# A change to a kernel

A Trainium2 kernel in raw Bass. Each change is traced through the code before it is run; then its result is given, and at the end why.

## The inputs

From the reference program:

~~~python
kernel_name = 'mk_macaron_d1_jaxref_r8_d0baf5'
~~~

The reference program's inputs, by name, type and shape:

~~~text
L0_attn_x: float32 [4, 1024, 128]
L0_attn_w_q12: float32 [128, 256]
L0_attn_w_k12: float32 [128, 256]
L0_attn_w_v: float32 [128, 128]
L0_attn_lambda_q1: float32 [128]
L0_attn_lambda_k1: float32 [128]
L0_attn_lambda_q2: float32 [128]
L0_attn_lambda_k2: float32 [128]
L0_ffn_Wr: float32 [8, 128]
L0_ffn_br: float32 [8]
L0_ffn_W1: float32 [8, 512, 128]
L0_ffn_b1: float32 [8, 512]
L0_ffn_W2: float32 [8, 128, 512]
L0_ffn_b2: float32 [8, 128]
L0_ffn_gamma: float32 [128]
L0_ffn_beta: float32 [128]
~~~

## The kernel

This version passes the check below. Parts that the changes do not touch are left out, as marked.

~~~python
import concourse.bass as bass
from concourse import mybir
import itertools
from contextlib import ExitStack
F32 = mybir.dt.float32
F32R = mybir.dt.float32r
I32 = mybir.dt.int32
ALU = mybir.AluOpType
ACT = mybir.ActivationFunctionType
AX_X = mybir.AxisListType.X
PE, DVE, ACTE = mybir.EngineType.PE, mybir.EngineType.DVE, mybir.EngineType.Activation
P = 128
# ... lines 13 to 15 left out
    def then(self, ins):
        ins.then_inc(self.sem, 1)
        self.n += 1
        self.eng.wait_ge(self.sem, self.n)
def macaron_kernel(nc, x_in, w_q12, w_k12, w_v, lq1, lk1, lq2, lk2, Wr, br, W1, b1, W2, b2, gamma, beta, out):
    BATCHES, S, D = x_in.shape
    E, F, _ = W1.shape
    TB = S // P
# ... lines 24 to 26 left out
    PAIRS = 2 * TB
    GB = BATCHES // 2
    GN = GB * S
    REGION = GN + P
# ... lines 31 to 34 left out
    EPS = 1e-5
    SCALE = float(D) ** -0.25
    LAMBDA_INIT = 0.8
    OUT_GAIN = (1.0 - LAMBDA_INIT) ** -2
    QG = 4
# ... lines 40 to 44 left out
    with ctx:
        def sb(name, cols, dt=F32, parts=P):
            return ctx.enter_context(nc.sbuf_tensor(name, [parts, cols], dt))
        def sem(name):
            return ctx.enter_context(nc.semaphore(name))
        banks = ctx.enter_context(nc.psum_tensor("banks", [P, 8 * 512], F32))
        def bank(i, a=0, b=512):
            return banks[:, i * 512 + a:i * 512 + b]
# ... lines 53 to 63 left out
        wv = sb("wv", D)
        ident, ones, upper = sb("ident", P), sb("ones", P), sb("upper", P)
        lamv, lamp, lame, nlam = sb("lamv", 4), sb("lamp", 2), sb("lame", 2), sb("nlam", 1)
        nhalf, minus = sb("nhalf", TB), sb("minus", 1)
        st_x, st_r = sb("st_x", TB * 6), sb("st_r", TB * 6)
# ... lines 69 to 84 left out
        shift = sb("shift", 2 * E)
        sidx = sb("sidx", GSLOTS, parts=1)
        block_at = sb("block_at", SLOTS, I32, parts=1)
        row_of = sb("row_of", SLOTS, I32, parts=1)
        padrows = sb("padrows", ROW)
        xn = [sb(f"xn{i}", TB * D) for i in range(2)]
        sum_r = sb("sum_r", TB * D)
        xnTh, xnTl = sb("xnTh", S, F32R), sb("xnTl", S, F32R)
# ... lines 93 to 108 stand in the diff
        zat = [0]
        def lent_z(n):
            zat[0] += n
            return zb[0:1, zat[0] - n:zat[0]]
# ... lines 113 to 133 stand in the diff
            "rows_copied", "tgtT_ps", "tgtT_sb", "logits_ps", "lg_read", "gap_ready", "gap_exp", "cnt_ready",
# ... lines 135 to 141 stand in the diff
        counts_ready = sem("counts_ready")
        found_rows = sem("found_rows")
        cc_ready = sem("cc_ready")
# ... lines 145 to 163 left out
        def staged(T, c, n=1):
            return w1s[:, T % 2 * F + c * P:T % 2 * F + (c + n) * P]
        def hT_at(T, c):
            return bank(2 + 2 * (T % 2) + 2 * c // FC, c % (FC // 2) * P, (c % (FC // 2) + 1) * P)
        def hT_of(T, c):
# ... lines 169 to 176 stand in the diff
        rs, nm = ([t[:, i * TB:(i + 1) * TB] for i in range(LN)] for t in (rss, nms))
        blocks_v = blocks[:, :].rearrange("p (e c) -> p e c", e=E)
        dest_v = dest[:, :].rearrange("p (t k) -> p t k", k=2)
        assert BATCHES == 4
# ... lines 181 to 190 left out
        def expert_offset(eng, s):
            _, values = nc.values_load_multi_w_load_instructions(
# ... lines 193 to 201 left out
        GROUPS = TB // QG
# ... lines 203 to 211 left out
        LAST_AT, LAST_BY = GSLOTS + 9, 9
        def halves_of(tiles):
            return range(tiles * TB // 2, (tiles + 1) * TB // 2)
# ... lines 215 to 224 left out
        def _(sp):
            for b in range(BATCHES):
                sp.dma_start(x[:, b * TB * D:(b + 1) * TB * D], x_v[b]).then_inc(x_loaded[b], 16)
            sp.dma_start(raw1.rearrange("f (g d) -> f g d", d=D), W1.rearrange("e (c f) d -> f (e c) d", f=P)).then_inc(w_loaded, 16)
            sp.dma_start(raw2.rearrange("d (e f) -> d e f", e=E), W2.rearrange("e d f -> d e f")).then_inc(w_loaded, 16)
            sp.dma_start(qkw[:, 0:2 * D], w_q12).then_inc(small_loaded, 16)
            sp.dma_start(qkw[:, 2 * D:4 * D], w_k12).then_inc(small_loaded, 16)
            sp.dma_start(wv[:, :], w_v).then_inc(small_loaded, 16)
            for i, l in enumerate((lq1, lk1, lq2, lk2)):
                sp.dma_start(lamv[:, i:i + 1], l.rearrange("(d a) -> d a", a=1)).then_inc(small_loaded, 16)
            sp.dma_start(gammab[:, :], gamma.partition_broadcast(P)).then_inc(small_loaded, 16)
            sp.dma_start(betab[:, :], beta.partition_broadcast(P)).then_inc(small_loaded, 16)
            sp.dma_start(blocks_v[:, :, B2_AT:BLOCK], b2.partition_broadcast(P)).then_inc(small_loaded, 16)
            sp.wait_ge(masks_made, 1)
            for g in range(2):
                sp.dma_start(rows[g][E * REGION:, :], padrows[:, :]).then_inc(pads_sent, 16)
            def pad(g, e):
                at = sp.value_load(carry_i[0:1, g * E + e:g * E + e + 1], min_val=0, max_val=E * REGION)
                sp.dma_start(rows[g][bass.ds(at, P), :], padrows[:, :]).then_inc(pads_sent, 16)
            def group_ready(p, g):
                sp.wait_ge(table_ready, 2 * p + g + 1)
                sp.wait_ge(pads_sent, 16 * (2 + E * (2 * p + g + 1)))
                for par in range(2):
                    sp.wait_ge(rows_sent[par], 16 * PAIRS * (2 * p + g + 1))
            def load(p, s):
                T, g = SLOTS * p + s, s // GSLOTS
                r = T % RING
                at = sp.value_load(row_of[0:1, s:s + 1], min_val=0, max_val=E * REGION)
                if T >= RING:
                    wait_apart(sp, (xT_ps, T - RING + 1))
                if T >= RING and p:
                    wait_apart(sp, y_gone(T))
                sp.dma_start(xt[:, r * ROW:(r + 1) * ROW], rows[g][bass.ds(at, P), :]).then_inc(xt_loaded[r], 16)
            def write_y(s):
                r = s % RING
                wait_apart(sp, (y_sb, s + 1))
                sp.dma_start(yrows[s // GSLOTS][s % GSLOTS * P:(s % GSLOTS + 1) * P, :], ys[:, r * D:(r + 1) * D]).then_inc(y_written[r], 16)
            def all_sent(g):
                for r in range(RING):
                    sp.wait_ge(y_sent[r], sent(SLOTS + GSLOTS * (g + 1), r) - sent(SLOTS, r))
            def pads(p, g):
                sp.wait_ge(counts_ready, 2 * p + g + 1)
# ... lines 267 to 270 left out
            sp.wait_ge(wT_ps, 2 * E)
            for s in range(SLOTS):
                if s == RING:
                    sp.wait_ge(counts_ready, 2)
# ... lines 275 to 280 left out
                    write_y(s - Y_BEHIND)
            for s in range(SLOTS - Y_BEHIND, SLOTS):
                write_y(s)
# ... lines 284 to 290 stand in the diff
                if 30 <= s < 30 + E:
                    pad(1, s - 30)
                if s == GSLOTS:
                    group_ready(1, 1)
                load(1, s)
                if s == GSLOTS + RING - 1:
                    all_sent(0)
                    for b in range(GB):
                        sp.dma_start(zs[b][:, :], results_v[b]).then_inc(zs_loaded[b], 16)
            all_sent(1)
            for b in range(GB, BATCHES):
                for h in range(2):
                    c = slice(h * TB * D, (h + 1) * TB * D)
                    sp.dma_start(zs[b][:, c], results_v[b][:, c]).then_inc((zs_loaded[b], zs_rest[b - GB])[h], 16)
            for b in range(GB):
                sp.wait_ge(x_done, b + 1)
                sp.dma_start(out_v[b], x[:, b * TB * D:(b + 1) * TB * D]).then_inc(stored, 16)
            for i in range(2 * GB):
                sp.wait_ge(x_done, GB + i + 1)
                c = slice(i % 2 * TB * D // 2, (i % 2 + 1) * TB * D // 2)
                sp.dma_start(out_v[GB + i // 2][:, c], x[:, (GB + i // 2) * TB * D:][:, c]).then_inc(stored, 16)
            sp.wait_ge(stored, 16 * 3 * GB)
        @block.gpsimd
        def _(pool):
# ... lines 315 to 336 left out
            def rstd(n, tiles=range(TB)):
                c = slice(tiles[0], tiles[-1] + 1)
                rs_n, nm_n = rs[n % LN][:, c], nm[n % LN][:, c]
                wait_apart(pool, (ln_stats, n + 1))
# ... lines 341 to 343 left out
                pool.tensor_scalar(nm_n, nm_n, -1.0, 0.0, ALU.mult, ALU.add).then_inc(ln_rstd, 1)
            def scatter(p, b, pieces=range(2 * TB)):
                if pieces[0] == 0:
                    wait_apart(pool, (slots_ready, BATCHES * p + b + 1), (rows_copied, BATCHES * p + b + 1))
                for i in pieces:
                    j, k = i // 2, i % 2
                    pool.indirect_dma_start(rows[b // GB], bass.IndirectOffsetOnAxis(slot_v[:, b, j, k:k + 1], 0),
                                            rows_of(p, b)[:, j, k, :], None).then_inc(rows_sent[b % 2], 16)
            def gather(b, pieces):
                for i in pieces:
# ... lines 354 to 358 left out
                    pool.indirect_dma_start(zb[:, i * D:(i + 1) * D], None, yrows[b // GB],
                                            bass.IndirectOffsetOnAxis(slot[:, b * PAIRS + i:b * PAIRS + i + 1], 0)).then_inc(z_loaded[i // TB], 16)
# ... lines 361 to 363 left out
            def send(s):
                T = SLOTS + s
                r = T % RING
                wait_apart(pool, (y_sb, T + 1))
                pool.indirect_dma_start(results, bass.IndirectOffsetOnAxis(xt_v[:, r, D:ROW].bitcast(I32), 0),
# ... lines 369 to 379 stand in the diff
                scatter(0, b)
            for s in range(SLOTS):
                wait_apart(pool, (y_sb, s + 1))
                if s < PAIRS:
                    i = 2 * s % PAIRS
                    scatter(0, GB + s // TB, range(i, i + 2))
# ... lines 386 to 396 left out
            def ratio(b, i):
                c = slice(i, i + 1)
                wait_apart(pool, (p_ready, 2 * (TB * b + i) + 2))
                steps.then(pool.tensor_tensor(cc[:, c], l2[:, c], minus[:, :], ALU.pow))
                pool.tensor_scalar(cc[:, c], cc[:, c], l1[:, c], nlam[:, 0:1], ALU.mult, ALU.mult).then_inc(cc_ready, 1)
            n = BATCHES + 2
# ... lines 403 to 415 stand in the diff
                        rstd(n)
                        n += 1
                    if b < 2 and 1 <= i:
                        gather(b + 2, range(16 * (i - 1) // 7, 16 * i // 7))
                    if b == 2 and i >= 6:
                        scatter(1, 0, range(3 * (i - 6), 3 * (i - 5)))
                    if b == 3 and i < 3:
# ... lines 423 to 433 stand in the diff
                    rstd(n)
                if ROWS_AT <= s < ROWS_AT + TB:
                    i = 2 * (s - ROWS_AT)
                    scatter(1, BATCHES - 1, range(i, i + 2))
# ... lines 438 to 442 left out
        def _(act):
# ... lines 444 to 446 left out
            def weights(experts):
                for g in experts:
                    act.wait_ge(wT_ps, 2 * g + 1)
                    act.activation(blocks_v[:, g, 0:F], bank(g % 2), ACT.Copy).then_inc(w1_sb, 1)
            def normalise(dst, src, n, tiles=range(TB)):
                act.wait_ge(ln_rstd, n + 1)
                for j in tiles:
                    ins = act.activation(dst(j), src[:, j * D:(j + 1) * D], ACT.Identity, scale=rs[n % LN][:, j:j + 1], bias=nm[n % LN][:, j:j + 1])
                return ins
            def make_rows(p, b, n, tiles=range(TB)):
                if p:
                    act.wait_ge(rows_sent[b % 2], 16 * PAIRS * (BATCHES // 2 + b // 2))
                ins = normalise(lambda j: rows_of(p, b)[:, j, 0, 0:D], x[:, b * TB * D:(b + 1) * TB * D], n, tiles)
# ... lines 460 to 466 stand in the diff
                act.wait_ge(rows_ready, BATCHES * p + b + 1)
                rb = rows_of(p, b)[:, :, 0, 0:D]
                act.activation(rows_of(p, b)[:, :, 1, 0:D], rb, ACT.Copy)
                act.activation(tgt[:, b * TB * D:(b + 1) * TB * D].rearrange("p (j d) -> p j d", j=TB), rb, ACT.Copy).then_inc(rows_copied, 1)
            def copy_tgtT(a, i):
                act.wait_ge(tgtT_ps, 2 * a + i + 1)
                act.activation(tgtT[:, i * 512:(i + 1) * 512], bank(rows_bank(a)), ACT.Copy).then_inc(tgtT_sb, 1)
            def gap(a):
                act.wait_ge(gap_ready, a + 1)
                act.activation(ex[:, :], ex[:, :], ACT.Exp).then_inc(gap_exp, 1)
            def copy_xT(T):
# ... lines 478 to 480 left out
                act.activation(xT_of(T), bank(0, 0, P), ACT.Copy).then_inc(xT_sb, 1)
            def stage_w1(T, at):
                if T >= 2:
                    act.wait_ge(hT_ps, 2 * T - 2)
                act.activation(staged(T, 0, FC), blocks[:, bass.ds(at, F)], ACT.Copy).then_inc(w1_sb, 1)
# ... lines 486 to 501 left out
            def copy_xnT(b):
                act.wait_ge(xnT_ps, b + 1)
                act.activation(xnTh[:, :], banks[:, 4 * 512:6 * 512], ACT.Copy).then_inc(xnTh_sb, 1)
            def copy_xm(b):
# ... lines 506 to 527 stand in the diff
                    pp, ll = ((p1[t % 3], l1), (p2[t % 2], l2))[m]
# ... lines 529 to 534 stand in the diff
                                   bias=nb[:, 2 * i + m:2 * i + m + 1], scale=1.0,
                                   accum_out=ll[:, i:i + 1]).then_inc(p_ready, 1)
                last, after = b > 0, b < BATCHES - 1
                a = BATCHES + b - 1
                for i in range(TB):
                    if last and not after and i == 6:
                        copy_tgtT(a, 0)
# ... lines 542 to 549 stand in the diff
                            copy_tgtT(a, 1)
                    probabilities(i, 0)
                    if after and i == TB - 1:
                        copy_xnT(b + 1)
# ... lines 554 to 591 stand in the diff
                if f >= GB and tiles[0]:
                    act.wait_ge(zs_rest[f - GB], 16)
                for j in tiles:
                    c = (f * TB + j) * 2
                    ins = act.activation(sums[f][:, j * D:(j + 1) * D], zs[f][:, 2 * j * D:(2 * j + 1) * D], ACT.Copy, scale=wts[:, c:c + 1])
                if tiles[-1] == TB - 1 or f >= GB:
                    ins.then_inc(weighted, 1)
            def rescale(f, tiles):
                n = 4 * BATCHES + (f if f < GB else 2 * f - GB + tiles[0] * 2 // TB)
                ins = normalise(lambda j: sums[f][:, j * D:(j + 1) * D], sums[f], n, tiles)
                if tiles[-1] == TB - 1 or f >= GB:
                    ins.then_inc(scaled, 1)
# ... lines 604 to 609 left out
            for b in range(BATCHES):
# ... lines 611 to 623 left out
                if b == 1:
                    act.wait_ge(lam_ps, 1)
                    act.activation(lame[:, :], bank(3, 2 * D, 2 * D + 2), ACT.Exp).then_inc(lam_exp, 1)
            n = BATCHES + 1
            act.wait_ge(table_ready, 2)
            for s in range(-2, SLOTS):
                step(0, s)
                if MERGE_AT + 25 <= s < MERGE_AT + 29:
                    j = 2 * (s - MERGE_AT - 25)
# ... lines 633 to 649 stand in the diff
                if s in (TURN_AT, TURN_AT + 1):
                    copy_tgtT(a, s - TURN_AT)
                if s == TURN_AT + 3:
                    copy_rows(1, b)
                if s == CHOOSE_AT + 3:
                    gap(a)
                if s == GSLOTS - 1:
                    act.wait_ge(table_ready, 4)
                for f in range(GB):
# ... lines 659 to 661 left out
                    scale = s - LAST_AT - 18 - LAST_BY * f
# ... lines 663 to 672 left out
        def _(pe):
# ... lines 674 to 677 left out
            def router_weights():
# ... lines 679 to 681 left out
                pe.transpose(bank(4, E, E + E * FC), b1r, ident[0:E * FC, 0:E * FC]).then_inc(wr_ps, 1)
# ... lines 683 to 696 left out
            def turn_rows(a, i):
# ... lines 698 to 700 left out
                elif a:
                    pe.wait_ge(tgtT_sb, 2 * a)
                    if rows_bank(a) == 7:
                        pe.wait_ge(slots_ready, a)
# ... lines 705 to 707 left out
            def logits(a):
                pe.wait_ge(tgtT_sb, 2 * a + 2)
                if a >= BATCHES:
                    pe.wait_ge(slots_ready, a)
                elif a >= 2:
                    pe.wait_ge(slots_ready, a - 1)
                lo = bank(route_bank(a), 0, G).rearrange("p (e t) -> p e t", e=E)
                for j in range(TB):
                    ins = pe.matmul(lo[:, :, j], tgtT[:, j * P:(j + 1) * P], wrT[:, :], start=True, stop=True)
                ins.then_inc(logits_ps, 1)
            def prefix(a):
                pe.wait_ge(cnt_ready, a + 1)
                pe.wait_ge(lg_read, a + 1)
                pe.matmul(bank(route_bank(a), 0, G), upper[:, :], cnt[:, :], start=True, stop=True)
                pe.matmul(bank(route_bank(a), G, 2 * G), ones[:, :], cnt[:, :], start=True, stop=True).then_inc(prefix_ps, 1)
            def turn_x(T):
# ... lines 724 to 727 left out
                pe.transpose(bank(0, 0, P), xt_v[:, r, 0:D], ident[:, :]).then_inc(xT_ps, 1)
# ... lines 729 to 752 left out
                    second(t, w_at.pop(s))
            def turn_xn(b):
                pe.wait_ge(xn_ready, b + 1)
# ... lines 756 to 762 stand in the diff
                pe.wait_ge(xnTl_sb, b + 1)
                for m in range(4):
                    if b:
                        pe.wait_ge(p_ready, 2 * TB * b - 1 + m // 2)
                    c, h = slice((m // 2) * D, (m // 2 + 1) * D), slice((m % 2) * 512, (m % 2 + 1) * 512)
                    three(bank(m), Mh[:, c], Ml[:, c], xnTh[:, h], xnTl[:, h]).then_inc(xm_ps, 1)
            def scores(b, i):
                for m in range(2):
                    if i:
                        pe.wait_ge(p_ready, 2 * (TB * b + i) + m - 1)
                    for h in range(2):
# ... lines 774 to 776 left out
                        c, k = slice(m * S + i * P, m * S + (i + 1) * P), slice(h * 512, (h + 1) * 512)
                        ins = three(bank(2 * m + h), xmh[:, c], xml[:, c], xnTh[:, k], xnTl[:, k])
                    ins.then_inc(s_ps, 1)
            def turn(b, i):
                t = TB * b + i
# ... lines 782 to 809 stand in the diff
                a = BATCHES + b - 1
                for i in range(TB):
                    if i == TB - 1:
                        turn(b, i - 2)
                    scores(b, i)
                    if b > 1 and i == 0:
# ... lines 816 to 852 stand in the diff
                turn_rows(0, i)
            logits(0)
            for b in range(BATCHES):
# ... lines 856 to 866 left out
                if b == 1:
                    pe.wait_ge(lam_in, 1)
                    pe.wait_ge(w2_sb, E)
                    pe.matmul(bank(3, 2 * D, 2 * D + 2), ones[:, :], lamp[:, :], start=True, stop=True).then_inc(lam_ps, 1)
# ... lines 871 to 882 left out
            pe.wait_ge(slots_ready, BATCHES)
            pe.wait_ge(table_ready, 2)
            for s in range(-2, SLOTS):
                step(0, s)
            turn_xn(0)
# ... lines 888 to 902 stand in the diff
                    pe.wait_ge(table_ready, 4)
                step(1, s)
                if s == TURN_AT + 2:
                    logits(a)
                if s == CHOOSE_AT + 3:
                    prefix(a)
        @block.vector
        def _(dve):
# ... lines 911 to 917 left out
            def small_weights():
# ... lines 919 to 922 left out
                dve.tensor_tensor(lamp[:, 1:2], lamv[:, 2:3], lamv[:, 3:4], ALU.mult).then_inc(lam_in, 1)
            def weights(experts):
                for g in experts:
                    dve.wait_ge(wT_ps, 2 * g + 2)
                    dve.tensor_copy(blocks_v[:, g, W2_AT:W2_AT + F], bank(2 + g % 2)).then_inc(w2_sb, 1)
# ... lines 928 to 931 left out
            def linked(ins):
                ins.then_inc(dve_step, 1)
                steps.n += 1
                wait_apart(dve, (dve_step, steps.n))
            def tile_stats(st, src, tiles=range(TB)):
                for j in tiles:
                    ins = dve.bn_stats(st[:, j * 6:(j + 1) * 6], src(j))
                return ins
            def batch_stats(st, n):
                for j in range(TB):
                    ins = dve.bn_aggr(mv[n % LN][:, j, :], st[:, j * 6:(j + 1) * 6])
                ins.then_inc(ln_stats, 1)
            def x_tile(b):
                return lambda j: x[:, (b * TB + j) * D:(b * TB + j + 1) * D]
            def sum_tile(j):
                return sum_r[:, j * D:(j + 1) * D]
            def x_stats(b, n):
                if n:
                    dve.wait_ge(ln_stats, n)
                linked(tile_stats(st_x, x_tile(b)))
                batch_stats(st_x, n)
            def read_logits(a):
                dve.wait_ge(logits_ps, a + 1)
                dve.tensor_tensor(by_expert(lg), bank(route_bank(a), 0, G).rearrange("p (e t) -> p e t", e=E), over_tiles(brb), ALU.add).then_inc(lg_read, 1)
            def choose(a):
                dve.wait_ge(lg_read, a + 1)
                for m, oh in ((m1, oh1), (m2, oh2)):
                    steps.then(dve.tensor_reduce(m[:, :], by_tile(lg), AX_X, ALU.max))
                    steps.then(dve.tensor_tensor(by_tile(eq), by_tile(lg), over_experts(m), ALU.is_equal))
                    yield
                    steps.then(dve.tensor_tensor(eq[:, :], eq[:, :], first[:, :], ALU.mult))
                    steps.then(dve.tensor_reduce(kk[:, :], by_tile(eq), AX_X, ALU.max))
                    yield
                    steps.then(dve.tensor_tensor(by_tile(oh), by_tile(eq), over_experts(kk), ALU.is_equal))
                    if oh is oh1:
                        steps.then(dve.scalar_tensor_tensor(lg[:, :], oh1[:, :], -3.0e38, lg[:, :], ALU.mult, ALU.add))
                        yield
                dve.tensor_tensor(cnt[:, :], oh1[:, :], oh2[:, :], ALU.add).then_inc(cnt_ready, 1)
                dve.tensor_tensor(ex[:, :], m2[:, :], m1[:, :], ALU.subtract).then_inc(gap_ready, 1)
                yield
            def place(a, b):
                par, p = b % 2, a // BATCHES
                if p:
                    dve.wait_ge(rows_sent[par], 16 * PAIRS * (a // 2))
# ... lines 976 to 998 left out
                dve.tensor_copy(slot[:, b * PAIRS:(b + 1) * PAIRS], sf).then_inc(slots_ready, 1)
                yield
            def at_once(pieces):
                for _ in pieces:
                    pass
# ... lines 1004 to 1115 left out
            def center(n, r, tiles=range(TB)):
                dve.wait_ge(ln_stats, n + 1)
# ... lines 1118 to 1127 left out
            def first_merge(n):
                pairs = [range(j, j + 2) for j in range(0, TB, 2)]
                for h in range(2):
                    half = pairs[h * len(pairs) // 2:(h + 1) * len(pairs) // 2]
# ... lines 1132 to 1172 left out
            def last_sums(b, n):
# ... lines 1174 to 1181 left out
                dve.wait_ge(ln_stats, n)
# ... lines 1183 to 1189 left out
            def half_sums(b, h, n):
                tiles = halves_of(h)
# ... lines 1192 to 1195 left out
                dve.wait_ge(ln_stats, n)
# ... lines 1197 to 1199 left out
                ins.then_inc(ln_stats, 1)
            def half_add(b, h):
                r, xb = sums[b][:, columns(0, h, 2)], x[:, columns(b, h, 2)]
                dve.wait_ge(scaled, BATCHES + GB + 2 * (b - GB) + h)
                rq = r.rearrange("p (j d) -> p j d", d=D)
                steps.then(dve.tensor_tensor(rq, rq, gammab[:, :].unsqueeze(1).broadcast_to([P, TB // 2, D]), ALU.mult))
                dve.tensor_tensor(xb, xb, r, ALU.add).then_inc(x_done, 1)
            def last_add(b):
                dve.wait_ge(scaled, BATCHES + b)
# ... lines 1209 to 1215 left out
            def xnT_rest(b):
                dve.wait_ge(xnTh_sb, b + 1)
                dve.tensor_tensor(xnTl[:, :], banks[:, 4 * 512:6 * 512], xnTh[:, :].bitcast(F32), ALU.subtract).then_inc(xnTl_sb, 1)
            def xm_rest(b):
                for m in range(4):
                    h = slice(m * 512, (m + 1) * 512)
                    dve.wait_ge(xmh_sb, 4 * b + m + 1)
                    dve.tensor_tensor(xml[:, h], bank(m), xmh[:, h].bitcast(F32), ALU.subtract).then_inc(xml_sb, 1)
            def add_values(b, g):
                dve.wait_ge(so_ready, GROUPS * b + g + 1)
# ... lines 1226 to 1232 stand in the diff
                def maxima(i):
                    for m in range(2):
                        c = slice(2 * i + m, 2 * i + m + 1)
                        dve.wait_ge(s_ps, 2 * (TB * b + i) + m + 1)
                        dve.tensor_reduce(nb[:, c], banks[:, 2 * m * 512:(2 * m + 2) * 512], AX_X, ALU.max, negate=True).then_inc(nb_ready, 1)
# ... lines 1238 to 1245 stand in the diff
                a = BATCHES + b - 1
                for i in range(TB):
                    maxima(i)
                    if i:
# ... lines 1250 to 1262 stand in the diff
                        linked(merge_tiles(b + 1, halves_of(1)))
                        batch_stats(st_r, n)
# ... lines 1265 to 1276 stand in the diff
                        at_once(table(0))
# ... lines 1278 to 1283 stand in the diff
                if not after:
                    at_once(place(a, b - 1))
                    add_values(b, 0)
                return n
            for b in range(2):
                dve.wait_ge(x_loaded[b], 16)
                x_stats(b, b)
# ... lines 1291 to 1294 left out
            for b in range(BATCHES):
# ... lines 1296 to 1301 left out
                if b == 2:
                    minus_lambda()
                    dve.wait_ge(qkT_ps, 1)
                    dve.tensor_copy(qkwT[:, :], bank(4)).then_inc(qkT_sb, 1)
# ... lines 1306 to 1308 left out
            dve.scalar_tensor_tensor(Ml[:, :], bank(3, 0, 2 * D), SCALE, Mh[:, :].bitcast(F32), ALU.mult, ALU.subtract).then_inc(M_sb, 1)
# ... lines 1310 to 1366 left out
            add_centered(3, n + 3, sums[3], halves_of(1)).then_inc(x_done, 1)
# ... lines 1368 to 1388 left out
~~~

## The check

Each version is built for the chip and then run in the instruction-level simulator with its race detector on. The run must end, and the outputs must be finite and agree with the reference within bounds. A version can fail by a data race, a semaphore race, a deadlock, NaN or inf, wrong values, a read of memory that it has not written, or a refusal by the build. The simulator fills memory that was never written with NaN and refuses most reads of bytes that still belong to an earlier tile.

## Change 1, to the kernel above

~~~diff
--- before.py
+++ after.py
@@ -93,16 +93,19 @@
         tgtT = sum_r
         xmh, xml = sb("xmh", 2 * S, F32R), sb("xml", 2 * S, F32R)
         qkw, qkwT = xn[0][:, 0:4 * D], xn[0][:, 4 * D:8 * D]
-        scratch = sb("scratch", 5 * S + 2 * TB * QG * P)
+        scratch = sb("scratch", 13 * S)
         p1 = [scratch[:, i * S:(i + 1) * S] for i in range(3)]
         p2 = [scratch[:, (3 + i) * S:(4 + i) * S] for i in range(2)]
-        dT = [scratch[:, 5 * S + g * TB * QG * P:5 * S + (g + 1) * TB * QG * P] for g in range(2)]
+        ATT = 13 * S // 2
+        dT = [scratch[:, ATT + i * S:ATT + (i + 1) * S] for i in range(2)]
+        osb, osq, xnT = (scratch[:, ATT + i * S:ATT + (i + 1) * S] for i in range(2, 5))
+        xnb, vb = xn
         at = [0]
         def lent(n):
             at[0] += n
             return scratch[:, at[0] - n:at[0]]
         xt, xT, w1s, hT, ys = lent(RING * ROW), lent(2 * P), lent(2 * F), lent(2 * F), lent(RING * D)
-        assert at[0] <= 2 * E * F
+        assert at[0] <= ATT
         more_rows = scratch[:, 2 * E * F:2 * E * F + 2 * TB * 2 * ROW]
         raw1, raw2 = scratch[:, 0:E * F], scratch[:, E * F:2 * E * F]
         zb = sb("zb", PAIRS * D)
@@ -113,21 +116,20 @@
         cmp1, after, found = zb[:, 0:E * GT], lent(PAIRS * E), lent(PAIRS)
         zat[0] = E * GT
         cmp2 = lent_z(GSLOTS * E)
-        assert at[0] <= 2 * E * F
+        assert at[0] <= ATT
         eidf, offf, roff = lent_z(GSLOTS), lent_z(GSLOTS), lent_z(GSLOTS)
         zs = [zb, xmh[:, :].bitcast(F32), xml[:, :].bitcast(F32), scratch[:, 0:PAIRS * D]]
-        sums = [sum_r, xn[0], xn[1], scratch[:, 5 * S + (2 * TB * QG - TB) * P:]]
+        sums = [sum_r, xn[0], xn[1], scratch[:, 12 * S:13 * S]]
         nb = sb("nb", 2 * TB)
         l1, l2 = sb("l1", TB), sb("l2", TB)
-        r1, cc = sb("r1", TB), sb("cc", TB)
-        oT = [t[:, 0:QG * P] for t in dT]
+        cc = sb("cc", TB)
         ss, so = sb("ss", TB), sb("so", TB)
         (router_loaded, router_ready, w_loaded, small_loaded, masks_made, pool_step, dve_step, wT_ps, w1_sb, w2_sb, wr_ps,
          lam_in, lam_ps, lam_exp, ln_stats, ln_rstd, rows_ready, rows_copied, tgtT_ps, tgtT_sb, logits_ps, lg_read,
          gap_ready, gap_exp, cnt_ready, prefix_ps, slots_ready, table_ready, pads_sent,
          xT_ps, xT_sb, hT_ps, hT_sb, y_ps, y_sb,
          z_used, xn_ready, xnT_ps, xnTh_sb, xnTl_sb, qkT_ps, qkT_sb, M_ps, M_sb, xm_ps, xmh_sb, xml_sb,
-         s_ps, nb_ready, p_ready, diff_ready, dT_ps, dT_sb, oT_ps, oT_sb, o_ps, values_added, beta_added,
+         s_ps, nb_ready, p_ready, diff_ready, dT_ps, dT_sb, xnT_sb, v_ps, v_sb, o_ps, o_sb, values_added, beta_added,
          ss_ready, so_ready, weighted, scaled, x_done, stored) = (sem(n) for n in (
             "router_loaded", "router_ready", "w_loaded", "small_loaded", "masks_made", "pool_step", "dve_step", "wT_ps",
             "w1_sb", "w2_sb", "wr_ps", "lam_in", "lam_ps", "lam_exp", "ln_stats", "ln_rstd", "rows_ready",
@@ -135,7 +137,7 @@
             "prefix_ps", "slots_ready", "table_ready", "pads_sent", "xT_ps", "xT_sb",
             "hT_ps", "hT_sb", "y_ps", "y_sb", "z_used", "xn_ready",
             "xnT_ps", "xnTh_sb", "xnTl_sb", "qkT_ps", "qkT_sb", "M_ps", "M_sb", "xm_ps", "xmh_sb", "xml_sb",
-            "s_ps", "nb_ready", "p_ready", "diff_ready", "dT_ps", "dT_sb", "oT_ps", "oT_sb", "o_ps",
+            "s_ps", "nb_ready", "p_ready", "diff_ready", "dT_ps", "dT_sb", "xnT_sb", "v_ps", "v_sb", "o_ps", "o_sb",
             "values_added", "beta_added", "ss_ready", "so_ready", "weighted", "scaled", "x_done", "stored"))
         zs_loaded = [sem(f"zs_loaded{b}") for b in range(BATCHES)]
         zs_rest = [sem(f"zs_rest{b}") for b in range(GB, BATCHES)]
@@ -169,8 +171,6 @@
             return hT[:, (T % 2 * FC + c) * P:(T % 2 * FC + c + 1) * P]
         def y_at(T):
             return bank((6, 1)[T % 2], 0, D)
-        def values_bank(b, g):
-            return 7 if (b, g) == (BATCHES - 1, GROUPS - 1) else 6
         def rows_of(p, b):
             return row_places[b % 2 if p else b]
         mv = [mvs[:, i * 2 * TB:(i + 1) * 2 * TB].rearrange("p (j c) -> p j c", c=2) for i in range(LN)]
@@ -284,7 +284,6 @@
             pads(1, 0)
             group_ready(1, 0)
             sp.wait_ge(dT_ps, TB * BATCHES)
-            sp.wait_ge(ss_ready, GROUPS * (BATCHES - 1) + 1)
             for s in range(SLOTS):
                 if s == 30:
                     sp.wait_ge(counts_ready, 4)
@@ -369,11 +368,12 @@
                                         ys[:, r * D:(r + 1) * D], None, bounds_check=2 * N - 1,
                                         oob_is_err=False).then_inc(y_sent[r], 16)
             def value_scale(b, g):
-                pool.wait_ge(ss_ready, GROUPS * b + g + 1)
+                pool.wait_ge(ss_ready, TB * b + (g + 1) * QG)
                 part = slice(g * QG, (g + 1) * QG)
-                steps.then(pool.tensor_scalar(so[:, part], ss[:, part], OUT_GAIN / D, OUT_GAIN * EPS, ALU.mult, ALU.add))
-                steps.then(pool.tensor_tensor(so[:, part], so[:, part], nhalf[:, 0:QG], ALU.pow))
-                pool.tensor_tensor(so[:, part], so[:, part], r1[:, part], ALU.mult).then_inc(so_ready, 1)
+                steps.then(pool.tensor_tensor(so[:, part], l1[:, part], l1[:, part], ALU.mult))
+                steps.then(pool.tensor_scalar(so[:, part], so[:, part], OUT_GAIN * EPS, 0.0, ALU.mult, ALU.add))
+                steps.then(pool.tensor_tensor(so[:, part], so[:, part], ss[:, part], ALU.add))
+                pool.tensor_tensor(so[:, part], so[:, part], nhalf[:, 0:QG], ALU.pow).then_inc(so_ready, 1)
             for b in range(BATCHES):
                 rstd(b)
             for b in range(GB):
@@ -403,13 +403,15 @@
             for b in range(BATCHES):
                 last, after = b > 0, b < BATCHES - 1
                 for i in range(TB):
+                    if i == TB - 1:
+                        value_scale(b, 0)
+                    if last and i == 2:
+                        value_scale(b - 1, 1)
                     ratio(b, i)
                     if after and i == 1:
                         rstd(n)
                         n += 1
-                    if last and i == 2 + after:
-                        value_scale(b - 1, 1)
-                    if last and i == 3 + after:
+                    if last and i == 3:
                         rstd(n)
                         n += 1
                     if after and i == 5:
@@ -423,11 +425,9 @@
                         scatter(1, 0, ((6, 7, 8), (9, 10, 11), (12, 13, 14, 15))[i])
                     if b == 3 and i >= 4:
                         scatter(1, 1, range(4 * (i - 4), 4 * (i - 3)))
-                value_scale(b, 0)
             assert n == 4 * BATCHES - 1
-            scatter(1, BATCHES - 2, range(14))
             value_scale(BATCHES - 1, 1)
-            scatter(1, BATCHES - 2, range(14, PAIRS))
+            scatter(1, BATCHES - 2)
             for s in range(SLOTS):
                 send(s)
                 if s == STATS_AT:
@@ -460,7 +460,7 @@
                 if tiles[-1] == TB - 1:
                     ins.then_inc(rows_ready, 1)
             def make_xn(b, n, tiles=range(TB)):
-                ins = normalise(lambda j: xn[b % 2][:, j * D:(j + 1) * D], x[:, b * TB * D:(b + 1) * TB * D], n, tiles)
+                ins = normalise(lambda j: xnb[:, j * D:(j + 1) * D], x[:, b * TB * D:(b + 1) * TB * D], n, tiles)
                 if tiles[-1] == TB - 1:
                     ins.then_inc(xn_ready, 1)
             def copy_rows(p, b):
@@ -506,22 +506,25 @@
                 for m in range(4):
                     act.wait_ge(xm_ps, 4 * b + m + 1)
                     act.activation(xmh[:, m * 512:(m + 1) * 512], bank(m), ACT.Copy).then_inc(xmh_sb, 1)
+            def copy_xnT_whole(b):
+                act.wait_ge(xnT_ps, b + 1)
+                act.activation(xnT, banks[:, 4 * 512:6 * 512], ACT.Copy).then_inc(xnT_sb, 1)
+            def copy_v(b):
+                act.wait_ge(v_ps, b + 1)
+                act.activation(vb[:, :], banks[:, 4 * 512:6 * 512], ACT.Copy).then_inc(v_sb, 1)
             def dT_copy(b, i):
-                act.wait_ge(dT_ps, TB * b + i + 1)
-                if b and i % QG == 0:
-                    act.wait_ge(oT_ps, GROUPS * (b - 1) + i // QG + 1)
-                act.activation(dT[i // QG].rearrange("p (k q) -> p k q", k=TB)[:, :, (i % QG) * P:(i % QG + 1) * P],
-                               banks[:, 4 * 512:6 * 512].rearrange("p (k q) -> p k q", k=TB), ACT.Copy).then_inc(dT_sb, 1)
-            def o_copy(b, g):
-                act.wait_ge(oT_ps, GROUPS * b + g + 1)
-                act.activation(oT[g], bank(values_bank(b, g)), ACT.Copy).then_inc(oT_sb, 1)
-            def squares(b, g):
-                act.wait_ge(o_ps, GROUPS * b + g + 1)
-                for q in range(QG):
-                    i = g * QG + q
-                    ins = act.activation(oT[g][:, q * D:(q + 1) * D], bank(values_bank(b, g), q * P, (q + 1) * P), ACT.Square,
-                                         scale=r1[:, i:i + 1], accum_out=ss[:, i:i + 1])
-                ins.then_inc(ss_ready, 1)
+                t = TB * b + i
+                act.wait_ge(dT_ps, t + 1)
+                if t >= 2:
+                    act.wait_ge(o_ps, t - 1)
+                act.activation(dT[t % 2], banks[:, 4 * 512:6 * 512], ACT.Copy).then_inc(dT_sb, 1)
+            def take_o(b, i):
+                c = slice(i * D, (i + 1) * D)
+                act.wait_ge(o_ps, TB * b + i + 1)
+                if b:
+                    act.wait_ge(values_added, GROUPS * (b - 1) + i // QG + 1)
+                act.activation(osb[:, c], bank(6, 0, D), ACT.Copy)
+                act.activation(osq[:, c], bank(6, 0, D), ACT.Square, scale=(OUT_GAIN / D) ** 0.5, accum_out=ss[:, i:i + 1]).then_inc(ss_ready, 1)
             def attention(b, n):
                 def probabilities(i, m):
                     t = TB * b + i
@@ -529,6 +532,8 @@
                     act.wait_ge(nb_ready, 2 * t + m + 1)
                     if m == 0 and t >= 3:
                         act.wait_ge(dT_ps, t - 2)
+                    if m == 0 and b and i % QG == 0:
+                        act.wait_ge(so_ready, GROUPS * (b - 1) + i // QG + 1)
                     if m == 1 and t >= 2:
                         act.wait_ge(diff_ready, t - 1)
                     act.activation(pp, banks[:, 2 * m * 512:(2 * m + 2) * 512], ACT.Exp,
@@ -542,8 +547,6 @@
                     if b == 0 and i == 0:
                         for r in range(RING):
                             act.wait_ge(y_written[r], sent(SLOTS, r))
-                    if last and not after and i == 2:
-                        o_copy(b - 1, 1)
                     if i == TB - 1:
                         dT_copy(b, i - 2)
                         if not after:
@@ -554,38 +557,44 @@
                     probabilities(i, 1)
                     if last and i == 0:
                         dT_copy(b - 1, TB - 1)
-                    if last and i == 2 + after:
-                        squares(b - 1, 1)
+                        take_o(b - 1, TB - 2)
+                    if last and i == 1:
+                        take_o(b - 1, TB - 1)
+                    if i == 1:
+                        copy_v(b)
                     if 2 <= i < TB - 1:
                         dT_copy(b, i - 2)
-                    if last and after and i == 2:
-                        o_copy(b - 1, 1)
+                    if 3 <= i:
+                        take_o(b, i - 3)
                     if b > 1 and i == 1:
                         copy_rows(1, b - 2)
                     if b > 1 and i == choose_tile(b) + 1:
                         gap(a - 1)
-                    if after and i == 2:
-                        normalise(lambda j: sum_r[:, j * D:(j + 1) * D], sum_r, n).then_inc(scaled, 1)
-                    if last and after and i == 5:
-                        make_rows(1, b - 1, n + after)
+                    if after and i in (2, 3):
+                        ins = normalise(lambda j: sum_r[:, j * D:(j + 1) * D], sum_r, n, halves_of(i - 2))
+                        if i == 3:
+                            ins.then_inc(scaled, 1)
+                    if last and after and i in (4, 5):
+                        make_rows(1, b - 1, n + 1, halves_of(i - 4))
                     if last and not after and i == 4:
                         make_rows(1, b - 1, n)
                     if after and i == 6:
                         make_xn(b + 1, n + after + last)
                 if after:
-                    o_copy(b, 0)
+                    copy_xnT_whole(b + 1)
                     if last:
                         copy_tgtT(a, 0)
                     copy_xm(b + 1)
-                    squares(b, 0)
-                else:
-                    o_copy(b, 0)
-                    gap(a)
-                    squares(b, 0)
-                    copy_rows(1, b - 1)
+                dT_copy(b, TB - 2)
+                take_o(b, TB - 3)
                 if last and after:
                     copy_tgtT(a, 1)
-                dT_copy(b, TB - 2)
+                if not after:
+                    gap(a)
+                    dT_copy(b, TB - 1)
+                    copy_rows(1, b - 1)
+                    take_o(b, TB - 2)
+                    take_o(b, TB - 1)
                 return n + 2 * after + last
             def weigh(f, tiles):
                 act.wait_ge(zs_loaded[f], 16)
@@ -633,17 +642,13 @@
                     make_xn(0, n, range(j, j + 2))
             copy_xnT(0)
             copy_xm(0)
+            copy_xnT_whole(0)
             n += 1
             for b in range(BATCHES):
                 n = attention(b, n)
             b, a = BATCHES - 1, 2 * BATCHES - 1
-            dT_copy(b, TB - 1)
             for s in range(-2, SLOTS):
                 step(1, s)
-                if s == -2:
-                    o_copy(b, 1)
-                if s == 0:
-                    squares(b, 1)
                 if s in (STATS_AT + 5, STATS_AT + 6):
                     j = 4 * (s - STATS_AT - 5)
                     make_rows(1, b, n, range(j, j + 4))
@@ -756,7 +761,7 @@
                 if b:
                     pe.wait_ge(dT_sb, TB * b - 2)
                 for t in range(TB):
-                    ins = pe.transpose(bank(4 + t // 4, (t % 4) * P, (t % 4 + 1) * P), xn[b % 2][:, t * D:(t + 1) * D], ident[:, :])
+                    ins = pe.transpose(bank(4 + t // 4, (t % 4) * P, (t % 4 + 1) * P), xnb[:, t * D:(t + 1) * D], ident[:, :])
                 ins.then_inc(xnT_ps, 1)
             def multiply_M(b):
                 pe.wait_ge(xnTh_sb, b + 1)
@@ -782,28 +787,28 @@
                 pe.wait_ge(diff_ready, t + 1)
                 if t:
                     pe.wait_ge(dT_sb, t)
+                if i == 0:
+                    pe.wait_ge(v_sb, b + 1)
                 if i == TB - 2 and b < BATCHES - 1:
-                    pe.wait_ge(xnTh_sb, b + 2)
                     pe.wait_ge(xnTl_sb, b + 2)
+                    pe.wait_ge(xnT_sb, b + 2)
                 for k in range(TB):
                     ins = pe.transpose(bank(4 + k // 4, (k % 4) * P, (k % 4 + 1) * P), p1[t % 3][:, k * P:(k + 1) * P], ident[:, :])
                 ins.then_inc(dT_ps, 1)
-            def values(b, g, half):
-                if half == 0:
-                    pe.wait_ge(dT_sb, TB * b + (g + 1) * QG)
-                    if values_bank(b, g) == 7:
-                        pe.wait_ge(slots_ready, BATCHES + b)
-                    elif GROUPS * b + g:
-                        pe.wait_ge(values_added, GROUPS * b + g)
-                for k in range(half * TB // 2, (half + 1) * TB // 2):
-                    ins = pe.matmul(bank(values_bank(b, g)), xn[b % 2][:, k * D:(k + 1) * D], dT[g][:, k * QG * P:(k + 1) * QG * P],
-                                    start=(k == 0), stop=(k == TB - 1))
-                if half:
-                    ins.then_inc(oT_ps, 1)
-            def multiply_Wv(b, g):
-                pe.wait_ge(oT_sb, GROUPS * b + g + 1)
-                for q in range(QG):
-                    ins = pe.matmul(bank(values_bank(b, g), q * P, (q + 1) * P), oT[g][:, q * P:(q + 1) * P], wv[:, :], start=True, stop=True)
+            def multiply_Wv(b):
+                pe.wait_ge(xnT_sb, b + 1)
+                if b:
+                    pe.wait_ge(dT_sb, TB * b)
+                for k in range(TB):
+                    ins = pe.matmul(bank(4 + k // 4, k % 4 * P, (k % 4 + 1) * P), xnT[:, k * P:(k + 1) * P], wv[:, :], start=True, stop=True)
+                ins.then_inc(v_ps, 1)
+            def values(b, i):
+                t = TB * b + i
+                pe.wait_ge(dT_sb, t + 1)
+                if t:
+                    pe.wait_ge(ss_ready, t)
+                for k in range(TB):
+                    ins = pe.matmul(bank(6, 0, D), dT[t % 2][:, k * P:(k + 1) * P], vb[:, k * D:(k + 1) * D], start=(k == 0), stop=(k == TB - 1))
                 ins.then_inc(o_ps, 1)
             def attention(b):
                 last, after = b > 0, b < BATCHES - 1
@@ -816,37 +821,39 @@
                         logits(a - 1)
                     if last and i == 0:
                         turn(b - 1, TB - 1)
+                        values(b - 1, TB - 2)
                     if last and i == 1:
-                        values(b - 1, 1, 0)
-                    if last and i == 1 + after:
-                        values(b - 1, 1, 1)
-                    if last and i == 2 + after:
-                        multiply_Wv(b - 1, 1)
+                        values(b - 1, TB - 1)
+                    if i == 1:
+                        multiply_Wv(b)
                     if b > 1 and i == choose_tile(b) + 1:
                         prefix(a - 1)
                     if 2 <= i < TB - 1:
                         turn(b, i - 2)
+                    if 3 <= i < TB - 1:
+                        values(b, i - 3)
                     if last and not after and i == 5:
                         turn_rows(a, 0)
-                    if i == 6:
-                        values(b, 0, 0)
                     if last and not after and i == 6:
                         turn_rows(a, 1)
                 if after:
                     turn_xn(b + 1)
-                    values(b, 0, 1)
+                else:
+                    logits(a)
+                values(b, TB - 4)
                 if last and after:
                     turn_rows(a, 0)
-                if not after:
-                    logits(a)
-                    values(b, 0, 1)
-                    prefix(a)
                 if after:
                     multiply_M(b + 1)
-                multiply_Wv(b, 0)
+                turn(b, TB - 2)
+                values(b, TB - 3)
                 if last and after:
                     turn_rows(a, 1)
-                turn(b, TB - 2)
+                if not after:
+                    prefix(a)
+                    turn(b, TB - 1)
+                    values(b, TB - 2)
+                    values(b, TB - 1)
             router_weights()
             pe.wait_ge(router_ready, 1)
             for i in range(2):
@@ -888,15 +895,9 @@
             multiply_M(0)
             for b in range(BATCHES):
                 attention(b)
-            b, a = BATCHES - 1, 2 * BATCHES - 1
-            turn(b, TB - 1)
-            values(b, 1, 0)
+            a = 2 * BATCHES - 1
             pe.wait_ge(table_ready, 3)
             for s in range(-2, SLOTS):
-                if s == -1:
-                    values(b, 1, 1)
-                if s == 0:
-                    multiply_Wv(b, 1)
                 if s in (TURN_AT, TURN_AT + 1):
                     turn_rows(a, s - TURN_AT)
                 if s == GSLOTS - 2:
@@ -1226,7 +1227,7 @@
                 for q in range(QG):
                     i = g * QG + q
                     xi = x_tile(b)(i)
-                    ins = dve.scalar_tensor_tensor(xi, bank(values_bank(b, g), q * P, (q + 1) * P), so[:, i:i + 1], xi, ALU.mult, ALU.add)
+                    ins = dve.scalar_tensor_tensor(xi, osb[:, i * D:(i + 1) * D], so[:, i:i + 1], xi, ALU.mult, ALU.add)
                 ins.then_inc(values_added, 1)
                 dve.wait_ge(values_added, GROUPS * b + g + 1)
             def attention(b, n):
@@ -1238,8 +1239,6 @@
                 def difference(i):
                     c = slice(i, i + 1)
                     dve.wait_ge(cc_ready, TB * b + i + 1)
-                    if i % QG == QG - 1:
-                        dve.reciprocal(r1[:, i - QG + 1:i + 1], l1[:, i - QG + 1:i + 1])
                     pp = p1[(TB * b + i) % 3]
                     dve.scalar_tensor_tensor(pp, p2[i % 2], cc[:, c], pp, ALU.mult, ALU.add).then_inc(diff_ready, 1)
                 last, after = b > 0, b < BATCHES - 1
@@ -1250,13 +1249,8 @@
                         difference(i - 1)
                     if after and i == TB - 1:
                         xnT_rest(b + 1)
-                    if not after and i == TB - 1:
-                        read_logits(a)
-                        at_once(choose(a))
                     if b > 1 and i == 0:
                         read_logits(a - 1)
-                    if last and i == 0:
-                        add_values(b - 1, 0)
                     if after and i == 0:
                         merge_tiles(b + 1, halves_of(0))
                     if after and i == 1:
@@ -1265,12 +1259,17 @@
                         n += 1
                     if b > 1 and i == choose_tile(b):
                         at_once(choose(a - 1))
-                    if after and i == 3:
+                    if last and i == 2:
+                        add_values(b - 1, 0)
+                        dve.wait_ge(ln_stats, n)
+                        tile_stats(st_x, x_tile(b - 1), halves_of(0))
+                    if last and i == 3:
+                        add_values(b - 1, 1)
+                        linked(tile_stats(st_x, x_tile(b - 1), halves_of(1)))
+                        batch_stats(st_x, n)
+                        n += 1
+                    if after and i == 4:
                         merge_add(b + 1)
-                    if last and i == 3 + after:
-                        add_values(b - 1, 1)
-                        x_stats(b - 1, n)
-                        n += 1
                     if b > 1 and i == place_tile(b):
                         at_once(place(a - 1, b - 2))
                     if b == BATCHES - 1 and i == 4:
@@ -1278,6 +1277,9 @@
                     if after and i == 5:
                         x_stats(b + 1, n)
                         n += 1
+                    if not after and i == TB - 1:
+                        read_logits(a)
+                        at_once(choose(a))
                 if after:
                     xm_rest(b + 1)
                 difference(TB - 1)
~~~

### Trace

1. The diff in order.
 - Scratch: total `13 * S`, `ATT = 13*S//2`, `dT` becomes two S-wide buffers. New `osb`, `osq`, `xnT`; `xnb, vb = xn`. The lent area is bounded by ATT and `sums[3]` is `12*S:13*S`.
 - `r1` and `oT` go. Semaphores `oT_ps`, `oT_sb` go; `xnT_sb`, `v_ps`, `v_sb`, `o_sb` come.
 - `values_bank` goes. SP loses its `ss_ready` wait.
 - Pool: `value_scale` has new arithmetic and places; one `rstd` moves.
 - ACT: `copy_xnT_whole`, `copy_v`, per-tile `dT_copy`, `take_o`, an `so_ready` wait, halves for two normalises, a new tail.
 - PE: `multiply_Wv` makes V in banks 4 and 5; `values` runs per tile in bank 6.
 - DVE: `add_values` reads `osb`; stats of x are split over i=2 and i=3; `read_logits(a)` and `choose(a)` come later.

2. Space. The code fixes TB*P = S and TB = 8 fits the 1024-column pairs of banks. Old scratch was 5S + 2*8*4*128 = 13S, so there is no growth. ATT = 6656. dT is at 6656..8704, osb 8704..9728, osq 9728..10752, xnT 10752..11776, sums[3] 12288..13312, its old place. p1 and p2 end at 5120. No attention buffers overlap. RING and ROW are in left-out lines, so the new assert cannot be summed; it only compares sizes. The semaphore tuple and the name list both gain the same four in the same order.

3. Is removing SP's `ss_ready` wait safe? Step buffers lie below ATT, and `load(1, s)` can only hit p1 or p2. `sp.wait_ge(dT_ps, TB * BATCHES)` covers the p1 reads; each `turn` waited `diff_ready`, which covers p2. dT and osb are above ATT. Closed.

4. more_rows from phase 0 may cover dT, osb and xnT. Has its scatter finished? `group_ready(0,·)` logic waits `rows_sent` before loads, and ACT's phase-0 steps depend on those loads; ACT writes xnT only after `step(0, ·)`. The phase-0 calls are partly left out, but the printed phase-1 form has that shape.

5. V. `multiply_Wv(0)` at i=1 waits `xnT_sb` 1; `multiply_M(0)` already waited `xnTl_sb`. For b=1 it waits `dT_sb` 8, from `dT_copy(0,7)` in ACT's i=0. `turn(b,0)` at i=2 waits `v_sb` b+1. Overwrite of vb: ACT at i=1 runs `take_o(b-1,7)`, which waits `o_ps` 8b, the last value matmul of b-1, then `copy_v(b)`. xnb is rewritten at i=6 after `copy_xnT(b)` saw `xnT_ps`. xnT is rewritten after `copy_v(b)`. All closed.

6. dT and bank 6. `dT_copy` of t waits `o_ps >= t-1`, so values(t-2) has read dT[t%2]. `values` of t waits `dT_sb >= t+1` and `ss_ready >= t`. Middle trip i=5, b=1: PE turns t=11, then values t=10 needs dT_sb 11 (ACT i=4) and ss_ready 10 (`take_o` of t=9, ACT i=4). ACT i=5 copies t=11, needing o_ps 10 (PE i=4), then takes o 10. No cycle. First use of bank 6 after phase-0 y: ACT waited all `y_written` at b=0, i=0, before dT_sb could reach 1.

7. Batch end, b=1. PE: turn(5), scores(7), `turn_xn(2)` needs dT_sb 14 (ACT at i=7 start), values(4), turn_rows, multiply_M, turn(6), values(5), turn_rows. ACT: probabilities(7,0), copy_xnT, probabilities(7,1), take_o(4), copy_xnT_whole, copy_tgtT, copy_xm, dT_copy(6) with o_ps 13, take_o(5), copy_tgtT. Each of ACT's waits on PE is met by an earlier PE item. Then turn(7), values(6) at i=0 and values(7) at i=1 match ACT.

8. Last batch. PE: logits(6), values(4), turn(6), values(5), prefix(6), turn(7), values(6), values(7). DVE: maxima(7), difference(6), read_logits, choose, difference(7), place. ACT: dT_copy(6), take_o(5), gap, dT_copy(7), copy_rows, take_o(6), take_o(7). choose needs no prefix, and gap follows choose. No cycle. Phase-1 y in bank 6 follows xT copies that ACT issues after take_o(7).

9. Is l1 or osb overwritten early? probabilities at i=0 waits `so_ready` 2(b-1)+1, given by Pool at i=7 of b-1, which needs ss_ready 8(b-1)+4 from ACT i=6. At i=4 it waits so_ready 2b, from Pool i=2, needing take_o(b-1,7) at ACT i=1. `take_o(b,0)` at i=3 waits values_added 2b-1, DVE i=2; take_o(b,4) at i=7 waits 2b, DVE i=3. ss is guarded by the same waits, and `so` follows through ss_ready. Closed.

10. Arithmetic. Old: r1/sqrt(G/D*sum(o*r1)^2 + G*EPS). Multiplying through by l1 gives (G*EPS*l1^2 + G/D*sum o^2)^-0.5. Square with scale (G/D)^0.5 gives the second term. `dT` block k is [keys, queries] and vb block k is [keys, D], so the product is diff @ (xn Wv), equal to the old order.

11. Norm counters. Pool n: 6 +2+3+3+1 = 15, as the assert asks. DVE emits merge stats at 1, x stats of b-1 at 3, x stats of b+1 at 5, the same order. ACT uses n, n+1, n+after+last. At i=2 DVE waits `ln_stats` n before rewriting st_x; nothing else touches st_x before i=3. `merge_add` at i=4 waits `scaled` from ACT i=3. sum_r becomes tgtT only after make_xn, behind merge_add; read_logits still precedes merge_tiles.

12. Banks 4 and 5: inside attention ACT's `copy_xnT_whole(b+1)` and DVE's `xnT_rest(b+1)` both only read them. What orders the two? DVE waits `xnTh_sb`; ACT waits only `xnT_ps`, passed already. take_o(4) does not depend on xnTl. They are unordered. Nothing is written: the next writer, `turn(b,TB-2)`, waits both `xnTl_sb` and `xnT_sb`. The Trainium skill's PSUM page says two engines reading one bank and quadrant together also collide. For batch 0 copy_xm stands between, so only later batches are exposed. A race detector over reads and writes has no conflicting write here; overlap in time is possible, with probabilities(7,1) and take_o delaying ACT.

13. Weighing. The buffers, counts and orders all close. The riskiest new access is copy_xnT_whole beside xnT_rest, a read against a read, with `pe.wait_ge(xnT_sb, b + 2)` guarding the overwrite. If that pair is treated as a bank conflict, B comes first; otherwise the version is expected to pass.

Verdict before the run: it passes the check (chance of passing: 70 in 100).

### Result

The version failed with a data race.

~~~text
PsumBankConflict: PSUM bank conflict (core 0): Activation READ(banks) and the earlier DVE READ(banks) both use PSUM bank 4, partitions 0-31, and nothing orders them: the earlier instruction is DVE instruction #635 and engine Activation is only synchronized with DVE instructions through #633.
Prior Instruction I-21399 : DVE TensorTensor wait:S[xnTh_sb]>=2 out=[dt.float32r@xnTl_set:[[1024, 128], [1, 1024]]] in=[dt.float32@banks_set+2048:[[4096, 128], [1, 1024]], dt.float32@xnTh_set:[[1024, 128], [1, 1024]]] op=AluOpType.subtract  update:S[xnTl_sb]++1
Current Instruction I-7537 : ACT Activation wait:S[xnT_ps]>=2 out=[dt.float32@scratch_set+10752:[[13312, 128], [1, 1024]]] in=[dt.float32@banks_set+2048:[[4096, 128], [1, 1024]], 0, 1, 0] func=ActivationFunctionType.Copy  update:S[xnT_sb]++1
~~~

## Trying a fix

Step 12 found it: ACT's `copy_xnT_whole` (I-7537, `xnT_ps>=2`) and DVE's earlier `xnT_rest` (I-21399, #635, `xnTh_sb>=2`) read bank 4, and ACT knows DVE only through #633. ACT must wait for `xnTl_sb`, which I-21399 itself increments.

~~~diff
--- before.py
+++ after.py
@@ -508,4 +508,5 @@
                     act.activation(xmh[:, m * 512:(m + 1) * 512], bank(m), ACT.Copy).then_inc(xmh_sb, 1)
             def copy_xnT_whole(b):
+                act.wait_ge(xnTl_sb, b + 1)
                 act.wait_ge(xnT_ps, b + 1)
                 act.activation(xnT, banks[:, 4 * 512:6 * 512], ACT.Copy).then_inc(xnT_sb, 1)
~~~

`xnT_rest(b)` makes the increment number b + 1 of `xnTl_sb`, so the whole copy follows its read of banks 4 and 5. DVE reaches it after `maxima(7)` and `difference(6)`, needing only earlier ACT work and `copy_xnT`, so no cycle appears. Batch 0 already had this order through `copy_xm`. The remaining risk is a second fault that the conflict hid, perhaps against left-out lines; passing is likely. Chance of passing: 83 in 100.

The patched version passed the check.

The pass confirms that the added wait removes the reported conflict and that the check finds no second fault behind it; the patched version was not run on a chip. It cures the fault: ACT's read starts only after DVE's read has ended. The forecast's "needing only earlier ACT work and `copy_xnT`" is false: `maxima(7)` waits PE's `s_ps`, and `difference(6)` waits Pool's `cc_ready`; neither needs the whole copy, so there is still no cycle. Moving the call after `copy_xm(b + 1)`, as for batch 0, would also order them.

## Why change 1 failed

The deciding rule is the one the message reports, and the Trainium skill's PSUM page agrees: two engines in one bank and quadrant conflict, reads against reads included. Before the change, the ACT read of banks 4 and 5 in `copy_xnT` came first, and `xnTh_sb` held DVE's read behind it.

A chip would be harmed when the two reads meet in one bank and quadrant: the page measures ScalarE-read with VectorE-read raising `PSUM_COLLISION` and mostly returning wrong data. Whether they meet there in this kernel was not tried on a chip.

The trace in hindsight. Step 12 found the exact pair, and rightly called it unordered. It went wrong with "A race detector over reads and writes has no conflicting write here". That assumed the detector looks only for a conflict with a write, which nothing in the printed check says, and the same step had just cited the page's rule on two reads. Step 13 then made the rule conditional and forecast a pass, and its "buffers, counts and orders all close" contradicts step 12.

The guard it named, `pe.wait_ge(xnT_sb, b + 2)`, protects the banks from PE's next overwrite and does nothing between ACT and DVE. Step 12's limit to later batches holds: before `copy_xnT_whole(0)`, `copy_xm(0)` waits `xm_ps`, which PE gives only after `pe.wait_ge(xnTl_sb, b + 1)`. In `attention`, the whole copy stands before `copy_xm(b + 1)`, so that chain came too late for it; the patched version waits on `xnTl_sb` directly.

To carry over. When a change adds a read of a PSUM bank and quadrant that another engine also reads or writes, find what orders the two accesses in every call position. A wait shared on the producer does not order the two readers, and a read-read pair is a conflict by the PSUM page.
